# A change to a kernel

A Trainium2 kernel in Tile for eight cores. Each change is traced through the code before it is run; then its result is given, and at the end why.

## The inputs

From the reference program:

~~~python
kernel_name = 'mk_decoder_preln_d1_seqx_r8_05e152'
~~~

The reference program's inputs, by name, type and shape, before any split over the cores:

~~~text
x: bfloat16 [32, 128, 128]
ctx_1024: bfloat16 [32, 128, 128]
L0_attn_w_qkv: bfloat16 [384, 128]
L0_attn_w_out: bfloat16 [128, 128]
L0_xattn_Wq: bfloat16 [128, 128]
L0_xattn_bq: bfloat16 [128]
L0_xattn_Wk: bfloat16 [128, 128]
L0_xattn_bk: bfloat16 [128]
L0_xattn_Wv: bfloat16 [128, 128]
L0_xattn_bv: bfloat16 [128]
L0_xattn_Wo: bfloat16 [128, 128]
L0_xattn_bo: bfloat16 [128]
L0_ffn_gate_w: bfloat16 [128, 8]
L0_ffn_w1: bfloat16 [8, 128, 512]
L0_ffn_w2: bfloat16 [8, 512, 128]
~~~

## The kernel

This version passes the check below. Lines that stand in the diff are not repeated here, as marked.

~~~python
import numpy as np
import ml_dtypes
# ... lines 3 to 8 stand in the diff
AX = mybir.AxisListType
# ... lines 10 to 25 stand in the diff
    self_gen = np.where((d >= 0) & (d < 32), 0.0, NEG)
    self_first = np.where((d >= 0) & (d < 32) & (ko >= 32), 0.0, NEG)
# ... lines 28 to 240 stand in the diff
            S.copy(out=ctxT[:, :, 32:160], in_=pc[:, 0:512].rearrange("p (b t) -> p b t", b=4))
            pk = mt()
            for b in range(4):
                T.matmul(pk[:, b * 128:b * 128 + 128], lhsT=wT[:, 7, :], rhs=ctxT[:, b, 32:160], start=True, stop=True)
# ... lines 245 to 358 stand in the diff
~~~

## The check

Each version is built for the chip and then run in the instruction-level simulator with its race detector on. The run must end, and the outputs must be finite and agree with the reference within bounds. A version can fail by a data race, a semaphore race, a deadlock, NaN or inf, wrong values, a read of memory that it has not written, or a refusal by the build. The simulator fills memory that was never written with NaN and refuses most reads of bytes that still belong to an earlier tile. Tile gives a tile its slot at its first write; tiles of one tag take their slots in the order in which the code first writes them, while other ready work may be reordered; a deadlock over slots is found when the kernel is built. The race detector takes semaphore waits and drains, with what follows from them, as order. Queue order serves between TensorE's matmuls and transposes, except in the row-tile case below; on another engine it does not order a compute instruction's write after an earlier compute instruction's read, whatever the distance. It also counts as data races, when nothing orders them, two engines on one PSUM bank and 32-partition quadrant, reads included; two matmuls from different row tiles of one tiling mode into one bank and quadrant; and two Pool instructions in which different Q7 cores both read or both write the same 16 partitions, the cores being counted from each operand's start partition. A wait on an engine's compute instruction covers its earlier compute instructions. Most reads of SBUF or PSUM bytes last written under another tensor's name are refused, padding included.

## Change 1, to the kernel above

~~~diff
--- before.py
+++ after.py
@@ -3,6 +3,7 @@
 from concourse import mybir
 F32 = mybir.dt.float32
 BF = mybir.dt.bfloat16
+I32 = mybir.dt.int32
 U32 = mybir.dt.uint32
 AF = mybir.ActivationFunctionType
 ALU = mybir.AluOpType
@@ -10,16 +11,16 @@
 NEG = -1.0e30
 SCALE = float(1.0 / np.sqrt(8.0))
 EPS = 1e-5
+REC_LO, REC_HI = 1.0e-25, 1.0e25
 def input_shard_spec():
     s = (("core_a", "core_b", "hbm"), None, None)
     return {"x": s, "ctx_1024": s}
 def _constants():
     i = np.arange(128)
     ident = np.eye(128, dtype=np.float32)
+    j = np.arange(128)
     perm = np.zeros((128, 128), np.float32)
-    j = np.arange(128)
     perm[8 * (j // 8) + (j % 8 + 4) % 8, j] = 1.0
-    i32s = np.tile(np.eye(32, dtype=np.float32), (4, 1))
     qq = np.arange(32)[:, None]
     ko = np.arange(64)[None, :]
     d = qq + 32 - ko
@@ -28,213 +29,309 @@
     w = 15 - d
     cross_gen = np.where((w >= 0) & (w < 16), 0.0, NEG)
     cross_first = np.where((w >= 0) & (w < 16) & (w <= qq), 0.0, NEG)
-    masks = [np.tile(m, (4, 1)) for m in (self_gen, self_first, cross_gen, cross_first)]
+    def rows(m, r0=0):
+        z = np.zeros((128, m.shape[1]), np.float32)
+        z[r0:r0 + m.shape[0]] = m
+        return z
+    mk = []
+    for gen, first in ((self_gen, self_first), (cross_gen, cross_first)):
+        mk.append(rows(np.concatenate([first, gen], axis=1)))
+        mk.append(rows(np.concatenate([gen, gen], axis=1)))
     vmask = ((i % 32) // 8)[:, None] == np.arange(4)[None, :]
-    vm = np.repeat(vmask[:, :, None], 256, axis=2).astype(np.float32).reshape(128, 1024)
+    vm = np.repeat(vmask[:, :, None], 128, axis=2).astype(np.float32).reshape(128, 512)
+    ow = np.zeros((128, 160), np.float32)
+    ow[:, 32:] = 1.0
+    cba = [ident, perm, mk[0], mk[1], vm, mk[2], mk[3], ow]
     dx = ((i % 32)[:, None] == np.arange(32)[None, :]).astype(np.float32)
     dx = np.repeat(dx[:, :, None], 16, axis=2).reshape(128, 512)
-    ones = np.ones((128, 128), np.float32)
-    ow = np.zeros((128, 4, 160), np.float32)
-    ow[:, :, 32:] = 1.0
     lsel = [((i // 32)[:, None] == 2 * cc + (i // 64)[None, :]).astype(np.float32) for cc in range(2)]
-    cb = np.concatenate([ident, perm, i32s] + masks + [vm, dx, ones, ow.reshape(128, 640)] + lsel, axis=1)
+    s1l = np.zeros((128, 128), np.float32)
+    for q in range(128):
+        s1l[q % 32 + (32 if q < 32 else 0), q] = 1.0
+    s1r = [rows(np.concatenate([a, b], axis=0)) for a, b in ((self_gen, self_first), (cross_gen, cross_first))]
+    cbb = [dx] + lsel + [s1l] + s1r
     inv = 1.0 / 10000.0 ** (np.arange(0, 8, 2, dtype=np.float64) / 8)
     ang = np.arange(128)[None, :] * inv[(i % 4)][:, None]
     sgn = np.where(i % 8 < 4, -1.0, 1.0)[:, None]
     iota = np.tile(np.arange(8, dtype=np.float64), (128, 1))
     cf = np.concatenate([np.cos(ang), np.sin(ang) * sgn, iota], axis=1).astype(np.float32)
-    return cb.astype(ml_dtypes.bfloat16), cf
+    bf = ml_dtypes.bfloat16
+    return np.concatenate(cba, axis=1).astype(bf), np.concatenate(cbb, axis=1).astype(bf), cf
 def kernel(tc, ins, outs):
     nc = tc.nc
-    cb_np, cf_np = _constants()
-    NB = cb_np.shape[1]
-    cb_d = nc.inline_tensor(cb_np.view(np.uint8), name="cb").bitcast(BF)
+    cba_np, cbb_np, cf_np = _constants()
+    cba_d = nc.inline_tensor(cba_np.view(np.uint8), name="cba").bitcast(BF)
+    cbb_d = nc.inline_tensor(cbb_np.view(np.uint8), name="cbb").bitcast(BF)
     cf_d = nc.inline_tensor(cf_np, name="cf")
     V, S, T, G = nc.vector, nc.scalar, nc.tensor, nc.gpsimd
-    with tc.sbuf_pool(name="sb", bufs=1) as sb, tc.sbuf_pool(name="wk", bufs=2) as wk:
+    with tc.sbuf_pool(name="sb", bufs=1) as sb, tc.sbuf_pool(name="wk", bufs=3) as wk, \
+            tc.psum_pool(name="pX", bufs=1) as pX, tc.psum_pool(name="pS", bufs=2) as pS, \
+            tc.psum_pool(name="pM", bufs=3) as pM:
         x = sb.tile([128, 4, 128], BF, name="x")
         nc.sync.dma_start(out=x[:], in_=ins["x"].rearrange("b t c -> t b c"))
-        cb = sb.tile([128, NB], BF, name="cbt")
-        nc.scalar.dma_start(out=cb[:], in_=cb_d[:, :])
+        wn = sb.tile([128, 8, 128], BF, name="wn")
+        nc.scalar.dma_start(out=wn[:, 0:3, :], in_=ins["L0_attn_w_qkv"].rearrange("(g p) c -> p g c", p=128))
+        cba = sb.tile([128, cba_np.shape[1]], BF, name="cbat")
+        nc.sync.dma_start(out=cba[:, 0:512], in_=cba_d[:, 0:512])
+        nc.scalar.dma_start(out=cba[:, 512:], in_=cba_d[:, 512:])
         cf = sb.tile([128, 264], F32, name="cft")
         nc.sync.dma_start(out=cf[:], in_=cf_d[:, :])
-        wn = sb.tile([128, 8, 128], BF, name="wn")
-        nc.sync.dma_start(out=wn[:, 0:3, :], in_=ins["L0_attn_w_qkv"].rearrange("(g p) c -> p g c", p=128))
-        for k, nm in enumerate(["L0_attn_w_out", "L0_xattn_Wq", "L0_xattn_Wk", "L0_xattn_Wv", "L0_xattn_Wo"]):
-            (nc.scalar if k % 2 else nc.sync).dma_start(out=wn[:, 3 + k, :], in_=ins[nm][:, :])
         ctx = sb.tile([128, 4, 128], BF, name="ctx")
         nc.sync.dma_start(out=ctx[:], in_=ins["ctx_1024"].rearrange("b t c -> t b c"))
+        for k, nm in enumerate(["L0_attn_w_out", "L0_xattn_Wq", "L0_xattn_Wk", "L0_xattn_Wv", "L0_xattn_Wo"]):
+            nc.sync.dma_start(out=wn[:, 3 + k, :], in_=ins[nm][:, :])
         bqk = sb.tile([128, 2], BF, name="bqk")
-        nc.gpsimd.dma_start(out=bqk[:, 0:1], in_=ins["L0_xattn_bq"].rearrange("(c o) -> c o", o=1))
-        nc.gpsimd.dma_start(out=bqk[:, 1:2], in_=ins["L0_xattn_bk"].rearrange("(c o) -> c o", o=1))
-        bvo = sb.tile([1, 2, 128], BF, name="bvo")
-        nc.gpsimd.dma_start(out=bvo[:, 0, :], in_=ins["L0_xattn_bv"].rearrange("(o c) -> o c", o=1))
-        nc.gpsimd.dma_start(out=bvo[:, 1, :], in_=ins["L0_xattn_bo"].rearrange("(o c) -> o c", o=1))
+        nc.sync.dma_start(out=bqk[:, 0:1], in_=ins["L0_xattn_bq"].rearrange("(c o) -> c o", o=1))
+        nc.sync.dma_start(out=bqk[:, 1:2], in_=ins["L0_xattn_bk"].rearrange("(c o) -> c o", o=1))
+        bvo = sb.tile([128, 2, 128], BF, name="bvo")
+        V.memset(bvo[:], 0.0)
+        nc.sync.dma_start(out=bvo[0:1, 0, :], in_=ins["L0_xattn_bv"].rearrange("(o c) -> o c", o=1))
+        nc.sync.dma_start(out=bvo[0:1, 1, :], in_=ins["L0_xattn_bo"].rearrange("(o c) -> o c", o=1))
         gw = sb.tile([128, 8], BF, name="gw")
-        nc.gpsimd.dma_start(out=gw[:], in_=ins["L0_ffn_gate_w"][:, :])
+        nc.sync.dma_start(out=gw[:], in_=ins["L0_ffn_gate_w"][:, :])
         w1 = sb.tile([128, 8, 512], BF, name="w1")
         w2 = sb.tile([128, 8, 512], BF, name="w2")
         for e0 in range(0, 8, 2):
-            nc.gpsimd.dma_start(out=w1[:, e0:e0 + 2, :], in_=ins["L0_ffn_w1"][e0:e0 + 2].rearrange("e c f -> c e f"))
-            nc.gpsimd.dma_start(out=w2[:, e0:e0 + 2, :].rearrange("p e (k c) -> p e k c", k=4),
-                                in_=ins["L0_ffn_w2"][e0:e0 + 2].rearrange("e (p k) c -> p e k c", k=4))
-        o = 0
-        def take(n):
-            nonlocal o
-            a = cb[:, o:o + n]
-            o += n
-            return a
-        ident, perm, i32s = take(128), take(128), take(32)
-        m_self = (take(64), take(64))
-        m_cross = (take(64), take(64))
-        vm = take(1024)
-        dx = take(512).rearrange("p (q h) -> p q h", h=16)
-        ones = take(128)
-        ow = take(640).rearrange("p (b t) -> p b t", b=4)
-        lsel = (take(128), take(128))
+            nc.sync.dma_start(out=w1[:, e0:e0 + 2, :], in_=ins["L0_ffn_w1"][e0:e0 + 2].rearrange("e c f -> c e f"))
+            nc.sync.dma_start(out=w2[:, e0:e0 + 2, :].rearrange("p e (k c) -> p e k c", k=4),
+                              in_=ins["L0_ffn_w2"][e0:e0 + 2].rearrange("e (p k) c -> p e k c", k=4))
+        cbb = sb.tile([128, cbb_np.shape[1]], BF, name="cbbt")
+        nc.sync.dma_start(out=cbb[:], in_=cbb_d[:, :])
+        def splitter(t):
+            o = [0]
+            def take(n):
+                a = t[:, o[0]:o[0] + n]
+                o[0] += n
+                return a
+            return take
+        take = splitter(cba)
+        ident, perm = take(128), take(128)
+        mk_self = (take(128), take(128))
+        vm = take(512)
+        mk_cross = (take(128), take(128))
+        ow = take(160)
+        e32 = ident[:, 0:32]
+        takeb = splitter(cbb)
+        dx = takeb(512).rearrange("p (q h) -> p q h", h=16)
+        lsel = (takeb(128), takeb(128))
+        s1l = takeb(128)
+        s1r = (takeb(64), takeb(64))
         cosT, sinT, iota = cf[:, 0:128], cf[:, 128:256], cf[:, 256:264]
+        mhalf = sb.tile([128, 4], F32, name="mhalf")
+        G.memset(mhalf[:], -0.5)
         bqkf = sb.tile([128, 2], F32, name="bqkf")
-        V.tensor_copy(out=bqkf[:], in_=bqk[:])
-        mhalf = sb.tile([128, 2], F32, name="mhalf")
-        G.memset(mhalf[:], -0.5)
         wT = sb.tile([128, 10, 128], BF, name="wT")
         xnT = sb.tile([128, 4, 160], BF, name="xnT")
         ctxT = sb.tile([128, 4, 160], BF, name="ctxT")
         Ks = sb.tile([128, 4, 160], BF, name="Ks")
         Kc = sb.tile([128, 4, 160], BF, name="Kc")
-        for t in (xnT, ctxT, Ks, Kc):
+        for t in (xnT, Ks, ctxT, Kc):
             G.memset(t[:, :, 0:32], 0.0)
         Vws = sb.tile([128, 8, 16, 9], BF, name="Vws")
         Vwc = sb.tile([128, 8, 16, 9], BF, name="Vwc")
         for t in (Vws, Vwc):
             G.memset(t[:, :, :, 8:9], 1.0)
-        x1 = sb.tile([128, 4, 128], F32, name="x1")
-        x2 = sb.tile([128, 4, 128], F32, name="x2")
         xfT = sb.tile([128, 512], BF, name="xfT")
         cw = sb.tile([128, 4, 8], F32, name="cw")
         xo = sb.tile([128, 4, 128], BF, name="xo")
-        every = sb.tile([128, 8, 512], BF, name="every")
-        def layernorm(src, dst):
-            st = wk.tile([128, 2, 6], F32, name="st")
-            mv = wk.tile([128, 2, 2], F32, name="mv")
-            rs = wk.tile([128, 2], F32, name="rs")
-            for b in range(2):
-                V.bn_stats(out=st[:, b, :], in_=src[:, b, :])
-            for b in range(2):
-                V.bn_aggr(out=mv[:, b, :], in_=st[:, b, :])
+        every = sb.tile([128, 2, 8, 256], BF, name="every")
+        recs = sb.tile([128, 8, 16], F32, name="recs")
+        recm = sb.tile([128, 8, 16], F32, name="recm")
+        xres = pX.tile([128, 4, 128], F32, name="xres")
+        def st():
+            return pS.tile([128, 2, 512], F32, name="S", tag="S")
+        def mt():
+            return pM.tile([128, 512], F32, name="m", tag="m")
+        def mtb():
+            return pM.tile([128, 1024], BF, name="mb", tag="m")
+        def ln_stats(src, n):
+            s6 = wk.tile([128, n, 6], F32, name=f"s6_{n}")
+            mv = wk.tile([128, n, 2], F32, name=f"mv_{n}")
+            rs = wk.tile([128, n], F32, name=f"rs_{n}")
+            for b in range(n):
+                V.bn_stats(out=s6[:, b, :], in_=src[:, b, :])
+                V.bn_aggr(out=mv[:, b, :], in_=s6[:, b, :])
             G.tensor_scalar(out=rs[:], in0=mv[:, :, 1], scalar1=EPS, scalar2=None, op0=ALU.add)
-            G.tensor_tensor(out=rs[:], in0=rs[:], in1=mhalf[:], op=ALU.pow)
-            for b in range(2):
-                V.tensor_scalar(out=dst[:, b, :], in0=src[:, b, :], scalar1=mv[:, b, 0:1], scalar2=rs[:, b:b + 1],
-                                op0=ALU.subtract, op1=ALU.mult)
-        with tc.psum_pool(name="pS", bufs=1) as pS, tc.psum_pool(name="pM", bufs=4) as pM:
-            def mt():
-                return pM.tile([128, 512], F32, name="m", tag="m")
-            def mtb():
-                return pM.tile([128, 1024], BF, name="mb", tag="m")
-            def attention(p, Q, K, Vw, masks, On):
-                neg = wk.tile([128, 2, 4, 4], BF, name="neg")
-                S1 = pS.tile([128, 4, 512], F32, name="S1", tag="S")
+            G.tensor_tensor(out=rs[:], in0=rs[:], in1=mhalf[:, 0:n], op=ALU.pow)
+            return mv, rs
+        def normalized(src_b, mv, rs, b):
+            xn = wk.tile([128, 128], BF, name="xn")
+            V.tensor_scalar(out=xn[:], in0=src_b, scalar1=mv[:, b, 0:1], scalar2=rs[:, b:b + 1],
+                            op0=ALU.subtract, op1=ALU.mult)
+            px = mtb()
+            T.transpose(px[:, 0:128], xn[:], ident)
+            return px
+        last_exp = [None]
+        def attention(b, Q, K, Vw, mk, s1rx, rec, safe):
+            Rt = None
+            if safe:
+                neg = wk.tile([128, 4, 4], BF, name="neg", bufs=1)
+                S1 = st()
+                S1v = S1[:].rearrange("p j (g v k) -> p j g v k", g=2, v=4)
+                for j in range(2):
+                    T.matmul(S1[:, j, :], lhsT=s1l, rhs=s1rx.unsqueeze(1).to_broadcast([128, 8, 64]),
+                             start=True, stop=False, skip_group_check=True)
+                for g in range(2):
+                    if g:
+                        for j in range(2):
+                            T.matmul(S1[:, j, 0:128], lhsT=bvo[:, 0, :], rhs=ident if False else zero[:],
+                                     start=False, stop=False, skip_group_check=True)
+                    for j in range(2):
+                        r = 2 * g + j
+                        R = slice(32 * r, 32 * r + 32)
+                        for v in range(4):
+                            for qb in range(4):
+                                C = slice(32 * qb, 32 * qb + 32)
+                                T.matmul(S1v[C, j, g, v, :], lhsT=Q[R, v, C], rhs=K[R, b, 32 * qb:32 * qb + 64],
+                                         start=False, stop=True, skip_group_check=True)
+                V.tensor_reduce(out=neg[:].rearrange("p (g j) v -> p j g v", j=2), in_=S1v, axis=AX.X, op=ALU.max,
+                                negate=True)
+                Rt = wk.tile([128, 32, 16], BF, name="Rt", bufs=1)
+                V.tensor_tensor(out=Rt[:], in0=dx,
+                                in1=neg[:].rearrange("p r v -> p (r v)").unsqueeze(1).to_broadcast([128, 32, 16]),
+                                op=ALU.mult)
+            S2 = st()
+            S2v = S2[:].rearrange("p j (g c v q) -> p j g c v q", g=2, c=2, v=4)
+            for g in range(2):
+                for j in range(2):
+                    for c in range(2):
+                        T.matmul(S2v[:, j, g, c], lhsT=mk[c], rhs=e32.unsqueeze(1).to_broadcast([128, 4, 32]),
+                                 start=(g == 0 and c == 0), stop=False, skip_group_check=True)
                 for qb in range(4):
+                    for j in range(2):
+                        r = 2 * g + j
+                        R = slice(32 * r, 32 * r + 32)
+                        a, c = qb % 2, qb // 2
+                        T.matmul(S2v[64 * a:64 * a + 64, j, g, c], lhsT=K[R, b, 32 * qb:32 * qb + 64],
+                                 rhs=Q[R, :, 32 * qb:32 * qb + 32], start=False, stop=not safe, skip_group_check=True)
+            if safe:
+                for c in range(2):
                     for r in range(4):
-                        R = slice(32 * r, 32 * r + 32)
-                        C = slice(32 * qb, 32 * qb + 32)
-                        T.matmul(S1[C, r, :], lhsT=i32s[R, :],
-                                 rhs=masks[1 if qb == 0 else 0][R, :].unsqueeze(1).to_broadcast([32, 8, 64]),
-                                 start=True, stop=False, skip_group_check=True)
-                for bb in range(2):
-                    for v in range(4):
-                        for qb in range(4):
-                            for r in range(4):
-                                R = slice(32 * r, 32 * r + 32)
-                                C = slice(32 * qb, 32 * qb + 32)
-                                t0 = bb * 128 + 32 * qb
-                                T.matmul(S1[C, r, (bb * 4 + v) * 64:(bb * 4 + v) * 64 + 64], lhsT=Q[R, v, t0:t0 + 32],
-                                         rhs=K[R, 2 * p + bb, 32 * qb:32 * qb + 64],
-                                         start=False, stop=True, skip_group_check=True)
-                for bb in range(2):
-                    V.tensor_reduce(out=neg[:, bb, :, :],
-                                    in_=S1[:].rearrange("p r (b v k) -> p b r v k", b=2, v=4)[:, bb],
-                                    axis=AX.X, op=ALU.max, negate=True)
-                Rt = wk.tile([128, 2, 32, 16], BF, name="Rt")
-                for bb in range(2):
-                    V.tensor_tensor(out=Rt[:, bb], in0=dx,
-                                    in1=neg[:, bb].rearrange("p r v -> p (r v)").unsqueeze(1).to_broadcast([128, 32, 16]),
-                                    op=ALU.mult)
-                S2 = pS.tile([128, 4, 512], F32, name="S2", tag="S")
-                S2v = S2[:].rearrange("p r (c v q) -> p r c v q", c=4, v=4)
-                for r in range(4):
-                    R = slice(32 * r, 32 * r + 32)
-                    T.matmul(S2v[64:128, r].rearrange("p c v q -> p (c v) q"), lhsT=masks[0][R, :],
-                             rhs=i32s[R, :].unsqueeze(1).to_broadcast([32, 16, 32]),
-                             start=True, stop=False, skip_group_check=True)
-                for par in range(2):
-                    for r in range(4):
-                        R = slice(32 * r, 32 * r + 32)
-                        T.matmul(S2v[0:64, r].rearrange("p (d e) v q -> p e d (v q)", e=2)[:, par], lhsT=masks[1 - par][R, :],
-                                 rhs=i32s[R, :].unsqueeze(1).to_broadcast([32, 8, 32]),
-                                 start=(par == 0), stop=False, skip_group_check=True)
-                for bb in range(2):
-                    for qb in range(4):
-                        for r in range(4):
-                            R = slice(32 * r, 32 * r + 32)
-                            a, c = qb % 2, bb * 2 + qb // 2
-                            t0 = bb * 128 + 32 * qb
-                            T.matmul(S2v[64 * a:64 * a + 64, r, c], lhsT=K[R, 2 * p + bb, 32 * qb:32 * qb + 64],
-                                     rhs=Q[R, :, t0:t0 + 32], start=False, stop=False, skip_group_check=True)
-                for c in range(4):
-                    for r in range(4):
-                        T.matmul(S2v[:, r, c], lhsT=lsel[c % 2],
-                                 rhs=Rt[:, c // 2, :, 4 * r:4 * r + 4].rearrange("p q v -> p v q"),
+                        T.matmul(S2v[:, r % 2, r // 2, c], lhsT=lsel[c],
+                                 rhs=Rt[:, :, 4 * r:4 * r + 4].rearrange("p q v -> p v q"),
                                  start=False, stop=True, skip_group_check=True)
-                P = wk.tile([128, 4, 4, 4, 32], BF, name="P")
-                S.activation(out=P[:].rearrange("p r c v q -> p r (c v q)"), in_=S2[:], func=AF.Exp, scale=SCALE)
-                O = pM.tile([128, 2, 16, 9], F32, name="O", tag="m")
-                for bb in range(2):
-                    for h in range(16):
-                        r, v = h // 4, h % 4
-                        for qb in range(4):
-                            a, c = qb % 2, bb * 2 + qb // 2
-                            T.matmul(O[32 * qb:32 * qb + 32, bb, h, :], lhsT=P[64 * a:64 * a + 64, r, c, v, :],
-                                     rhs=Vw[64 * a:64 * a + 64, 4 * p + c, h, :], start=True, stop=True,
-                                     skip_group_check=True)
-                rec = wk.tile([128, 2, 16], F32, name="rec")
-                V.reciprocal(out=rec[:], in_=O[:, :, :, 8])
-                V.tensor_tensor(out=On[:].rearrange("p b (h d) -> p b h d", d=8), in0=O[:, :, :, 0:8],
-                                in1=rec[:].unsqueeze(3).to_broadcast([128, 2, 16, 8]), op=ALU.mult)
-            def out_proj(p, On, wo, bias, resid, dst):
-                ps = mtb()
-                for bb in range(2):
-                    T.transpose(ps[:, bb * 128:bb * 128 + 128], On[:, bb, :], ident)
-                OT = wk.tile([128, 256], BF, name="OT")
-                S.copy(out=OT[:], in_=ps[:, 0:256])
-                py = mt()
-                for bb in range(2):
-                    T.matmul(py[:, bb * 128:bb * 128 + 128], lhsT=OT[:, bb * 128:bb * 128 + 128], rhs=wo,
-                             start=True, stop=bias is None)
-                    if bias is not None:
-                        T.matmul(py[:, bb * 128:bb * 128 + 128], lhsT=ones[0:1, :], rhs=bias, start=False, stop=True)
-                V.tensor_tensor(out=dst, in0=py[:, 0:256].rearrange("p (b c) -> p b c", b=2), in1=resid, op=ALU.add)
-            pw = mtb()
-            for k, (s, idm) in enumerate([(0, ident), (1, ident), (0, perm), (1, perm), (2, ident)]):
-                T.transpose(pw[:, k * 128:k * 128 + 128], wn[:, s, :], idm)
-            S.copy(out=wT[:, 0:5, :].rearrange("p k c -> p (k c)"), in_=pw[:, 0:640])
+            P = wk.tile([128, 2, 2, 2, 4, 32], BF, name="P")
+            last_exp[0] = S.activation(out=P[:].rearrange("p j g c v q -> p j (g c v q)"), in_=S2[:], func=AF.Exp, scale=SCALE)
+            Om = mt()
+            O = Om[:, 0:144].rearrange("p (h d) -> p h d", d=9)
+            for h in range(16):
+                r, v = h // 4, h % 4
+                for qb in range(4):
+                    a, c = qb % 2, qb // 2
+                    T.matmul(O[32 * qb:32 * qb + 32, h, :], lhsT=P[64 * a:64 * a + 64, r % 2, r // 2, c, v, :],
+                             rhs=Vw[64 * a:64 * a + 64, 2 * b + c, h, :], start=True, stop=True, skip_group_check=True)
+            V.reciprocal(out=rec, in_=O[:, :, 8])
+            On = wk.tile([128, 128], BF, name="On")
+            V.tensor_tensor(out=On[:].rearrange("p (h d) -> p h d", d=8), in0=O[:, :, 0:8],
+                            in1=rec.unsqueeze(2).to_broadcast([128, 16, 8]), op=ALU.mult)
+            return On
+        def out_proj(b, On, wo, bias):
+            ps = mtb()
+            T.transpose(ps[:, 0:128], On[:], ident)
+            OT = wk.tile([128, 128], BF, name="OT")
+            S.copy(out=OT[:], in_=ps[:, 0:128])
+            if bias is not None:
+                T.matmul(xres[:, b, :], lhsT=ow[:, 32:160], rhs=bias, start=False, stop=False, skip_group_check=True)
+            T.matmul(xres[:, b, :], lhsT=OT[:], rhs=wo, start=False, stop=True, skip_group_check=True)
+        def vwin(bs, src, w, bias, Vw):
+            nb = len(bs)
+            pv = mt()
+            items = [(i, b, c, a) for i, b in enumerate(bs) for c in range(2) for a in range(2)]
+            for i, b, c, a in items:
+                q0 = 64 * c + 32 * a
+                o0 = (2 * i + c) * 128
+                T.matmul(pv[64 * a:64 * a + 64, o0:o0 + 128], lhsT=src[:, b, q0:q0 + 64], rhs=w,
+                         start=True, stop=bias is None, skip_group_check=True)
+                if bias is not None:
+                    T.matmul(pv[64 * a:64 * a + 64, o0:o0 + 128], lhsT=ow[:, q0:q0 + 64], rhs=bias,
+                             start=False, stop=True, skip_group_check=True)
+            S.copy(out=Vw[:, 2 * bs[0]:2 * bs[0] + 2 * nb, :, 0:8],
+                   in_=pv[:, 0:256 * nb].rearrange("p (c h d) -> p c h d", c=2 * nb, d=8))
+        def init_xres():
+            T.matmul(xres[:].rearrange("p b c -> p (b c)"), lhsT=ident, rhs=x[:].rearrange("p b c -> p (b c)"),
+                     start=True, stop=False, skip_group_check=True)
+        def self_attn(b, mv, rs, rec, safe):
+            px = normalized(x[:, b, :], mv, rs, b)
+            S.copy(out=xnT[:, b, 32:160], in_=px[:, 0:128])
+            pq = mt()
+            for j in range(4):
+                T.matmul(pq[:, j * 128:j * 128 + 128], lhsT=wT[:, j, :], rhs=xnT[:, b, 32:160], start=True, stop=True)
+            vwin([b], xnT, wT[:, 4, :], None, Vws)
+            t1 = wk.tile([128, 2, 128], BF, name="t1")
+            t2 = wk.tile([128, 2, 128], BF, name="t2")
+            V.tensor_tensor(out=t1[:], in0=pq[:, 0:256].rearrange("p (k t) -> p k t", k=2),
+                            in1=cosT.unsqueeze(1).to_broadcast([128, 2, 128]), op=ALU.mult)
+            V.tensor_tensor(out=t2[:], in0=pq[:, 256:512].rearrange("p (k t) -> p k t", k=2),
+                            in1=sinT.unsqueeze(1).to_broadcast([128, 2, 128]), op=ALU.mult)
+            qr = wk.tile([128, 128], BF, name="qr")
+            V.tensor_tensor(out=qr[:], in0=t1[:, 0, :], in1=t2[:, 0, :], op=ALU.add)
+            V.tensor_tensor(out=Ks[:, b, 32:160], in0=t1[:, 1, :], in1=t2[:, 1, :], op=ALU.add)
+            Q = wk.tile([128, 4, 128], BF, name="Q")
+            V.tensor_tensor(out=Q[:], in0=vm.rearrange("p (v t) -> p v t", v=4),
+                            in1=qr[:].unsqueeze(1).to_broadcast([128, 4, 128]), op=ALU.mult)
+            On = attention(b, Q, Ks, Vws, mk_self, s1r[0], rec, safe)
+            out_proj(b, On, wT[:, 5, :], None)
+        def cross_attn(b, rec, safe):
+            mv, rs = ln_stats(xres[:, b:b + 1, :], 1)
+            px = normalized(xres[:, b, :], mv, rs, 0)
+            xT = wk.tile([128, 128], BF, name="xT")
+            S.copy(out=xT[:], in_=px[:, 0:128])
+            pq = mt()
+            T.matmul(pq[:, 0:128], lhsT=wT[:, 6, :], rhs=xT[:], start=True, stop=True)
+            qr = wk.tile([128, 128], BF, name="qr")
+            V.tensor_scalar(out=qr[:], in0=pq[:, 0:128], scalar1=bqkf[:, 0:1], scalar2=None, op0=ALU.add)
+            Q = wk.tile([128, 4, 128], BF, name="Q")
+            V.tensor_tensor(out=Q[:], in0=vm.rearrange("p (v t) -> p v t", v=4),
+                            in1=qr[:].unsqueeze(1).to_broadcast([128, 4, 128]), op=ALU.mult)
+            On = attention(b, Q, Kc, Vwc, mk_cross, s1r[1], rec, safe)
+            out_proj(b, On, wT[:, 9, :], bvo[:, 1, :])
+        def ffn_in(b):
+            mv, rs = ln_stats(xres[:, b:b + 1, :], 1)
+            px = normalized(xres[:, b, :], mv, rs, 0)
+            S.copy(out=xfT[:, 128 * b:128 * b + 128], in_=px[:, 0:128])
+        def gate(p):
+            B = slice(2 * p, 2 * p + 2)
+            pg = mt()
+            for bb in range(2):
+                T.matmul(pg[:, bb * 8:bb * 8 + 8], lhsT=xfT[:, (2 * p + bb) * 128:(2 * p + bb) * 128 + 128], rhs=gw[:],
+                         start=True, stop=True)
+            lg = wk.tile([128, 2, 8], F32, name="lg")
+            V.tensor_copy(out=lg[:], in_=pg[:, 0:16].rearrange("p (b e) -> p b e", b=2))
+            m8 = wk.tile([128, 2, 8], F32, name="m8")
+            ix = wk.tile([128, 2, 8], U32, name="ix")
+            ixf = wk.tile([128, 2, 2], F32, name="ixf")
+            for bb in range(2):
+                V.max(out=m8[:, bb, :], in_=lg[:, bb, :])
+                V.max_index(out=ix[:, bb, :], in_max=m8[:, bb, :], in_values=lg[:, bb, :])
+            V.tensor_copy(out=ixf[:], in_=ix[:, :, 0:2])
+            df = wk.tile([128, 2], F32, name="df")
+            V.tensor_tensor(out=df[:], in0=m8[:, :, 0], in1=m8[:, :, 1], op=ALU.subtract)
+            th = wk.tile([128, 2], F32, name="th")
+            S.activation(out=th[:], in_=df[:], func=AF.Tanh, scale=0.5)
+            c12 = wk.tile([128, 2, 2], F32, name="c12")
+            V.tensor_scalar(out=c12[:, :, 0], in0=th[:], scalar1=0.5, scalar2=0.5, op0=ALU.mult, op1=ALU.add)
+            V.tensor_scalar(out=c12[:, :, 1], in0=th[:], scalar1=-0.5, scalar2=0.5, op0=ALU.mult, op1=ALU.add)
+            u = wk.tile([128, 2, 2, 8], F32, name="u")
+            for bb in range(2):
+                for k in range(2):
+                    V.tensor_scalar(out=u[:, k, bb, :], in0=iota, scalar1=ixf[:, bb, k:k + 1], scalar2=c12[:, bb, k:k + 1],
+                                    op0=ALU.is_equal, op1=ALU.mult)
+            V.tensor_tensor(out=cw[:, B, :], in0=u[:, 0], in1=u[:, 1], op=ALU.add)
+        zero = sb.tile([128, 128], BF, name="zero")
+        G.memset(zero[:], 0.0)
+        init_xres()
+        mv0, rs0 = ln_stats(x[:], 4)
+        pw = mtb()
+        for k, (s, idm) in enumerate([(0, ident), (1, ident), (0, perm), (1, perm), (2, ident)]):
+            T.transpose(pw[:, k * 128:k * 128 + 128], wn[:, s, :], idm)
+        S.copy(out=wT[:, 0:5, :].rearrange("p k c -> p (k c)"), in_=pw[:, 0:640])
+        def rest_of_weights():
             pw2 = mtb()
             for k in range(5):
                 T.transpose(pw2[:, k * 128:k * 128 + 128], wn[:, 3 + k, :], ident)
-            S.copy(out=wT[:, 5:10, :].rearrange("p k c -> p (k c)"), in_=pw2[:, 0:640])
-            def vwin(p, src, w, bias, Vw, ssl):
-                pv = mt()
-                for c in range(4):
-                    b, d = 2 * p + c // 2, c % 2
-                    for a in range(2):
-                        q0 = 64 * d + 32 * a
-                        T.matmul(pv[64 * a:64 * a + 64, c * 128:c * 128 + 128], lhsT=src[:, b, q0:q0 + 64], rhs=w,
-                                 start=True, stop=bias is None, skip_group_check=True)
-                        if bias is not None:
-                            T.matmul(pv[64 * a:64 * a + 64, c * 128:c * 128 + 128], lhsT=ow[0:1, b, q0:q0 + 64], rhs=bias,
-                                     start=False, stop=True, skip_group_check=True)
-                S.copy(out=Vw[:, 4 * p:4 * p + 4, :, 0:8], in_=pv[:].rearrange("p (c h d) -> p c h d", c=4, d=8))
+            V.tensor_copy(out=wT[:, 5:10, :].rearrange("p k c -> p (k c)"), in_=pw2[:, 0:640])
+            V.tensor_copy(out=bqkf[:], in_=bqk[:])
+        def context_kv():
             pc = mtb()
             for b in range(4):
                 T.transpose(pc[:, b * 128:b * 128 + 128], ctx[:, b, :], ident)
@@ -245,114 +342,100 @@
             S.activation(out=Kc[:, :, 32:160], in_=pk[:].rearrange("p (b t) -> p b t", b=4), func=AF.Identity,
                          bias=bqkf[:, 1:2], scale=1.0)
             for p in range(2):
-                vwin(p, ctxT, wT[:, 8, :], bvo[0:1, 0, :], Vwc, None)
-            for p in range(2):
+                vwin([2 * p, 2 * p + 1], ctxT, wT[:, 8, :], bvo[:, 0, :], Vwc)
+        for b in range(4):
+            self_attn(b, mv0, rs0, recs[:, b, :], False)
+            if b == 0:
+                rest_of_weights()
+            if b == 1:
+                context_kv()
+        for b in range(4):
+            cross_attn(b, recs[:, 4 + b, :], False)
+        exp_done = last_exp[0]
+        for b in range(4):
+            ffn_in(b)
+            if b % 2:
+                gate(b // 2)
+        mm = wk.tile([128, 2], F32, name="mm", bufs=1)
+        bad = wk.tile([128, 2], BF, name="bad", bufs=1)
+        V.tensor_reduce(out=mm[:, 0:1], in_=recs[:].rearrange("p a h -> p (a h)"), axis=AX.X, op=ALU.max)
+        V.tensor_reduce(out=mm[:, 1:2], in_=recs[:].rearrange("p a h -> p (a h)"), axis=AX.X, op=ALU.min)
+        V.tensor_scalar(out=bad[:, 0:1], in0=mm[:, 0:1], scalar1=REC_HI, scalar2=None, op0=ALU.is_gt)
+        V.tensor_scalar(out=bad[:, 1:2], in0=mm[:, 1:2], scalar1=REC_LO, scalar2=None, op0=ALU.is_lt)
+        pf = mt()
+        for k in range(2):
+            T.matmul(pf[0:1, 0:1], lhsT=bad[:, k:k + 1], rhs=ow[:, 32:33], start=(k == 0), stop=(k == 1))
+        flag = wk.tile([1, 1], I32, name="flag", bufs=1)
+        V.tensor_copy(out=flag[:], in_=pf[0:1, 0:1])
+        steps = [(p, e) for p in range(2) for e in range(8)]
+        Hs, hTs = {}, {}
+        def up(i, H=None):
+            p, e = steps[i]
+            if H is None:
+                H = st()
+            Hs[i] = H
+            Hv = H[:].rearrange("p j (k t) -> p (j k) t", k=2)
+            w1v = w1[:, e, :].rearrange("p (f k) -> p k f", k=4)
+            for k in range(4):
+                T.matmul(Hv[:, k, :], lhsT=w1v[:, k, :], rhs=xfT[:, 256 * p:256 * p + 256], start=True, stop=True)
+        def act(i, hT=None):
+            if hT is None:
+                hT = wk.tile([128, 4, 256], BF, name="hT")
+            hTs[i] = hT
+            g = S.activation(out=hT[:], in_=Hs[i][:].rearrange("p j (k t) -> p (j k) t", k=2), func=AF.Gelu)
+            return g
+        def down(i):
+            p, e = steps[i]
+            hT = hTs[i]
+            Y = mt()
+            Yv = Y[:, 0:256].rearrange("p (b c) -> p b c", b=2)
+            for bb in range(2):
+                for k in range(4):
+                    T.matmul(Yv[:, bb, :], lhsT=hT[:, k, bb * 128:bb * 128 + 128], rhs=w2[:, e, k * 128:k * 128 + 128],
+                             start=(k == 0), stop=(k == 3))
+            ys = wk.tile([128, 2, 128], BF, name="ys")
+            V.tensor_tensor(out=ys[:], in0=Yv, in1=cw[:, 2 * p:2 * p + 2, e:e + 1].to_broadcast([128, 2, 128]), op=ALU.mult)
+            T.matmul(xres[:, 2 * p:2 * p + 2, :].rearrange("p b c -> p (b c)"), lhsT=ident,
+                     rhs=ys[:].rearrange("p b c -> p (b c)"), start=False, stop=True, skip_group_check=True)
+        up(0)
+        up(1)
+        g0 = act(0)
+        dep = mybir.DependencyInfo(mybir.DependencyClass.NoSync, mybir.DependencyReason.DATA)
+        tc.add_manual_dep(g0.ins, exp_done.ins.name, dep, reason="keep the table sets apart")
+        act(1)
+        up(2)
+        unsafe = nc.values_load(flag[0:1, 0:1], min_val=0, max_val=256)
+        with tc.If(unsafe != 0):
+            init_xres()
+            for b in range(4):
+                self_attn(b, mv0, rs0, recm[:, b, :], True)
+                cross_attn(b, recm[:, 4 + b, :], True)
+                ffn_in(b)
+                if b % 2:
+                    gate(b // 2)
+            up(0)
+            act(0, hTs[0])
+            up(1)
+            act(1, hTs[1])
+            up(2, Hs[2])
+        for i in range(2, 16):
+            act(i)
+            if i + 1 < 16:
+                up(i + 1)
+            down(i - 2)
+            if i == 15:
+                down(14)
+                down(15)
+            if i - 2 in (7,) or i == 15:
+                p = 0 if i != 15 else 1
                 B = slice(2 * p, 2 * p + 2)
-                xn = wk.tile([128, 2, 128], BF, name="xn")
-                layernorm(x[:, B, :], xn)
-                px = mtb()
+                V.tensor_copy(out=xo[:, B, :], in_=xres[:, B, :])
+                ev = every[:, p]
+                with tc.collective(replica_groups=[list(range(8))], shared_outs=[ev], sems=1) as cc:
+                    (recv,) = cc.sems
+                    cc.remote_dma_broadcast_einops(ev, xo[:, B, :].rearrange("p b c -> p (b c)"), remote_sem=recv,
+                                                   repeat="R p f -> S p R f")
+                    cc.wait_inc(recv, 16, acquire=[ev])
                 for bb in range(2):
-                    T.transpose(px[:, bb * 128:bb * 128 + 128], xn[:, bb, :], ident)
-                S.copy(out=xnT[:, B, 32:160], in_=px[:, 0:256].rearrange("p (b t) -> p b t", b=2))
-                pq, pp = mt(), mt()
-                for dst, o2 in ((pq, 0), (pp, 2)):
-                    for j in range(2):
-                        T.matmul(dst[:, j * 256:j * 256 + 256], lhsT=wT[:, o2 + j, :], rhs=xnT[:, B, 32:160],
-                                 start=True, stop=True)
-                vwin(p, xnT, wT[:, 4, :], None, Vws, None)
-                t1 = wk.tile([128, 4, 128], BF, name="t1")
-                t2 = wk.tile([128, 4, 128], BF, name="t2")
-                V.tensor_tensor(out=t1[:], in0=pq[:].rearrange("p (k t) -> p k t", k=4),
-                                in1=cosT.unsqueeze(1).to_broadcast([128, 4, 128]), op=ALU.mult)
-                V.tensor_tensor(out=t2[:], in0=pp[:].rearrange("p (k t) -> p k t", k=4),
-                                in1=sinT.unsqueeze(1).to_broadcast([128, 4, 128]), op=ALU.mult)
-                V.tensor_tensor(out=Ks[:, B, 32:160], in0=t1[:, 2:4, :], in1=t2[:, 2:4, :], op=ALU.add)
-                qr = wk.tile([128, 256], BF, name="qr")
-                V.tensor_tensor(out=qr[:].rearrange("p (b t) -> p b t", b=2), in0=t1[:, 0:2, :], in1=t2[:, 0:2, :], op=ALU.add)
-                Q = wk.tile([128, 4, 256], BF, name="Q")
-                V.tensor_tensor(out=Q[:], in0=vm.rearrange("p (v t) -> p v t", v=4),
-                                in1=qr[:].unsqueeze(1).to_broadcast([128, 4, 256]), op=ALU.mult)
-                On = wk.tile([128, 2, 128], BF, name="On")
-                attention(p, Q, Ks, Vws, m_self, On)
-                out_proj(p, On, wT[:, 5, :], None, x[:, B, :], x1[:, B, :])
-            for p in range(2):
-                B = slice(2 * p, 2 * p + 2)
-                xn = wk.tile([128, 2, 128], BF, name="xn")
-                layernorm(x1[:, B, :], xn)
-                px = mtb()
-                for bb in range(2):
-                    T.transpose(px[:, bb * 128:bb * 128 + 128], xn[:, bb, :], ident)
-                xT = wk.tile([128, 256], BF, name="xT")
-                S.copy(out=xT[:], in_=px[:, 0:256])
-                pq = mt()
-                T.matmul(pq[:, 0:256], lhsT=wT[:, 6, :], rhs=xT[:], start=True, stop=True)
-                qr = wk.tile([128, 256], BF, name="qr")
-                V.tensor_scalar(out=qr[:], in0=pq[:, 0:256], scalar1=bqkf[:, 0:1], scalar2=None, op0=ALU.add)
-                Q = wk.tile([128, 4, 256], BF, name="Q")
-                V.tensor_tensor(out=Q[:], in0=vm.rearrange("p (v t) -> p v t", v=4),
-                                in1=qr[:].unsqueeze(1).to_broadcast([128, 4, 256]), op=ALU.mult)
-                On = wk.tile([128, 2, 128], BF, name="On")
-                attention(p, Q, Kc, Vwc, m_cross, On)
-                out_proj(p, On, wT[:, 9, :], bvo[0:1, 1, :], x1[:, B, :], x2[:, B, :])
-            for p in range(2):
-                B = slice(2 * p, 2 * p + 2)
-                xn = wk.tile([128, 2, 128], BF, name="xn")
-                layernorm(x2[:, B, :], xn)
-                px = mtb()
-                for bb in range(2):
-                    T.transpose(px[:, bb * 128:bb * 128 + 128], xn[:, bb, :], ident)
-                S.copy(out=xfT[:, 256 * p:256 * p + 256], in_=px[:, 0:256])
-                pg = mt()
-                for bb in range(2):
-                    T.matmul(pg[:, bb * 8:bb * 8 + 8], lhsT=xfT[:, (2 * p + bb) * 128:(2 * p + bb) * 128 + 128], rhs=gw[:],
-                             start=True, stop=True)
-                lg = wk.tile([128, 2, 8], F32, name="lg")
-                V.tensor_copy(out=lg[:], in_=pg[:, 0:16].rearrange("p (b e) -> p b e", b=2))
-                m8 = wk.tile([128, 2, 8], F32, name="m8")
-                ix = wk.tile([128, 2, 8], U32, name="ix")
-                ixf = wk.tile([128, 2, 2], F32, name="ixf")
-                for bb in range(2):
-                    V.max(out=m8[:, bb, :], in_=lg[:, bb, :])
-                    V.max_index(out=ix[:, bb, :], in_max=m8[:, bb, :], in_values=lg[:, bb, :])
-                V.tensor_copy(out=ixf[:], in_=ix[:, :, 0:2])
-                df = wk.tile([128, 2], F32, name="df")
-                V.tensor_tensor(out=df[:], in0=m8[:, :, 0], in1=m8[:, :, 1], op=ALU.subtract)
-                th = wk.tile([128, 2], F32, name="th")
-                S.activation(out=th[:], in_=df[:], func=AF.Tanh, scale=0.5)
-                c12 = wk.tile([128, 2, 2], F32, name="c12")
-                V.tensor_scalar(out=c12[:, :, 0], in0=th[:], scalar1=0.5, scalar2=0.5, op0=ALU.mult, op1=ALU.add)
-                V.tensor_scalar(out=c12[:, :, 1], in0=th[:], scalar1=-0.5, scalar2=0.5, op0=ALU.mult, op1=ALU.add)
-                u = wk.tile([128, 2, 8], F32, name="u")
-                for bb in range(2):
-                    V.tensor_scalar(out=u[:, bb, :], in0=iota, scalar1=ixf[:, bb, 0:1], scalar2=c12[:, bb, 0:1],
-                                    op0=ALU.is_equal, op1=ALU.mult)
-                    V.tensor_scalar(out=cw[:, 2 * p + bb, :], in0=iota, scalar1=ixf[:, bb, 1:2], scalar2=c12[:, bb, 1:2],
-                                    op0=ALU.is_equal, op1=ALU.mult)
-                V.tensor_tensor(out=cw[:, B, :], in0=cw[:, B, :], in1=u[:], op=ALU.add)
-        with tc.psum_pool(name="pH", bufs=2) as pH, tc.psum_pool(name="pY", bufs=2) as pY, tc.psum_pool(name="pA", bufs=2) as pA:
-            for p in range(2):
-                B = slice(2 * p, 2 * p + 2)
-                acc = pA.tile([128, 2, 128], F32, name="acc")
-                for e in range(8):
-                    H = pH.tile([128, 4, 256], F32, name="H")
-                    w1v = w1[:, e, :].rearrange("p (f k) -> p k f", k=4)
-                    for k in range(4):
-                        T.matmul(H[:, k, :], lhsT=w1v[:, k, :], rhs=xfT[:, 256 * p:256 * p + 256], start=True, stop=True)
-                    hT = wk.tile([128, 4, 256], BF, name="hT")
-                    S.activation(out=hT[:], in_=H[:], func=AF.Gelu)
-                    Y = pY.tile([128, 2, 128], F32, name="Y")
-                    for bb in range(2):
-                        for k in range(4):
-                            T.matmul(Y[:, bb, :], lhsT=hT[:, k, bb * 128:bb * 128 + 128], rhs=w2[:, e, k * 128:k * 128 + 128],
-                                     start=(k == 0), stop=(k == 3))
-                    ys = wk.tile([128, 2, 128], BF, name="ys")
-                    V.tensor_tensor(out=ys[:], in0=Y[:], in1=cw[:, B, e:e + 1].to_broadcast([128, 2, 128]), op=ALU.mult)
-                    T.matmul(acc[:].rearrange("p b c -> p (b c)"), lhsT=ident, rhs=ys[:].rearrange("p b c -> p (b c)"),
-                             start=(e == 0), stop=(e == 7))
-                V.tensor_tensor(out=xo[:, B, :], in0=acc[:], in1=x2[:, B, :], op=ALU.add)
-        with tc.collective(replica_groups=[list(range(8))], shared_outs=[every[:]], sems=1) as cc:
-            (recv,) = cc.sems
-            cc.remote_dma_broadcast_einops(every[:], xo[:].rearrange("p b c -> p (b c)"), remote_sem=recv, repeat="R p f -> S p R f")
-            cc.wait_inc(recv, 16, acquire=[every[:]])
-        nc.sync.dma_start(out=outs[0].rearrange("(r b) t c -> t r b c", r=8),
-                          in_=every[:].rearrange("p r (b c) -> p r b c", b=4))
+                    nc.sync.dma_start(out=outs[0].rearrange("(r b) t c -> b t r c", b=4)[2 * p + bb],
+                                      in_=ev.rearrange("p r (b c) -> b p r c", b=2)[bb])
~~~

### Trace

1. The diff in order, without judgement.
- Constants: one `cb` becomes `cba` (ident, perm, four masks, `vm`, `ow`) and `cbb` (`dx`, `lsel`, `s1l`, `s1r`); `vm` shrinks to 512 columns and `ow` to `[128, 160]`.
- Pools: `wk` goes to 3 buffers; PSUM pools `pX` (1), `pS` (2), `pM` (3) last for the whole kernel.
- Loads: the gpsimd DMAs move to `nc.sync`; `bvo` becomes 128 rows with a memset.
- `xres` in PSUM replaces `x1`, `x2` and `acc`.
- `attention` works per batch, without max subtraction unless `safe`; row tiles share banks with `g`.
- `rest_of_weights` and `context_kv` become functions, called inside the self-attention loop.
- A flag, `nc.values_load` and `tc.If` guard a safe recomputation.
- The FFN is pipelined by `up`, `act`, `down`; the output goes by two collectives over `every[:, p]`.

2. Constants. `cba` widths are 128+128+128+128+512+128+128+160 = 1440; the two DMAs cover 0:512 and 512:1440. `take` reads ident, perm, `mk_self`, `vm`, `mk_cross`, `ow` in the order of `cba = [ident, perm, mk[0], mk[1], vm, mk[2], mk[3], ow]`. `cbb` is 512+256+128+128 = 1024, read in order. In `attention`, `lhsT=mk[c]` with `rhs=e32` gives out[m, v, q] = mk[q, m]. For c=0, rows 0-63 get `first` (qb=0) and rows 64-127 get `gen` (qb=1); for c=1 both get `gen`. The layout agrees.

3. PSUM space. `xres` is 4 x 128 fp32 = 2 KiB, one bank; `S` is `[128, 2, 512]`, two banks times two slots; `m` is one bank times three. 1+4+3 = 8 banks, exactly the eight in the Trainium skill's "PSUM" page. No excess.

4. Row tiles in `S2`. Do two row tiles meet in one bank? With r = 2g+j, g=0 uses rows 0 in bank j=0 and rows 32 in bank j=1; g=1 uses rows 64 and 96 in those same banks. Between them the code writes full-height masks for g=1: `T.matmul(S2v[:, j, g, c], lhsT=mk[c], ...)` into both banks. In code order the 32-row tiles of g=0 and g=1 are separated by 128-row matmuls. `start=(g == 0 and c == 0)` clears each bank once; the other mask writes find clear bits and overwrite. In `O`, qb 0 and 2 use row tile 0, qb 1 and 3 row tile 64, each in its own quadrant. No fault visible here, given queue order on the bank.

5. `xres`. `init_xres` uses `start=True` over all 512 columns, and every other write uses `start=False`, so it adds. VectorE reads share the bank with TensorE writes for other batches, but they lie within one tensor, whose same-bank pairs of engines are serialized. `bn_stats` and `tensor_scalar` have only one PSUM tensor input. Closed.

6. Weights, first trip of the self loop. Who writes `wT`? Before the loop:
`S.copy(out=wT[:, 0:5, :].rearrange("p k c -> p (k c)"), in_=pw[:, 0:640])`
This writes indices 0, 1, 2, 3, 4 only. The other writer is in `rest_of_weights`:
`V.tensor_copy(out=wT[:, 5:10, :].rearrange("p k c -> p (k c)"), in_=pw2[:, 0:640])`

7. Who reads them in trip b=0? `self_attn(0, ...)` reads `wT[:, j, :]` for j=0..3 and `wT[:, 4, :]` in `vwin`: all written. It then ends with
`out_proj(b, On, wT[:, 5, :], None)`
which issues `T.matmul(xres[:, b, :], lhsT=OT[:], rhs=wo, start=False, stop=True, ...)` with `wo = wT[:, 5, :]`. Is index 5 written by then? The loop is
`self_attn(b, mv0, rs0, recs[:, b, :], False)` then `if b == 0: rest_of_weights()`.
The call that writes index 5 comes after the call that reads it.

8. Could scheduling put the copy first? Dependencies come from the access history in trace order. The matmul's read is recorded first, so the copy into 5:10 is a write after a read and must follow that matmul. The reorder freedom covers only independent ready work. The old code called for `pw2` and its copy to `wT[:, 5:10, :]` before any attention, so calling that block only after `self_attn(0, ...)` is what loses the order. `wT` comes from `sb` with `bufs=1` and its own name, and no line preloads it. The bytes of index 5 are therefore unwritten at the b=0 output projection, on every schedule.

9. Consequence. The matmul into `xres[:, 0, :]` reads unwritten bytes, filled with NaN in the simulator. Trips b=1, 2, 3 read `wT[:, 5, :]` after the copy and are in order. If the read went through, batch 0 would carry the damage to `cross_attn(0)`, `recs`, the gate and the output. The safe branch could only recompute afterwards, and the read itself has already taken place.

10. Other reads after their writers. `context_kv` runs after b=1, hence after `bqkf` and `wT[:, 7, :]`, `wT[:, 8, :]`; `cross_attn` runs after all of it. `bvo` has its memset and then the row-0 DMAs, so full-height bias matmuls with `ow` add row 0 only. `zero` is memset before the first `attention` call. Pads of `xnT`, `Ks`, `ctxT`, `Kc` and the ones columns of `Vws`, `Vwc` are memset. Only index 5 is early.

11. Slots. `up(0)`, `up(1)` take both `S` slots; `act(0)` frees one for `up(2)`, and `act(1)` the other. Inside the `If`, H2 stays live, leaving one slot: S1 is released by `tensor_reduce`, then S2, then released by the exp; `up(0)`, `act(0)`, `up(1)`, `act(1)` follow one at a time, and `up(2, Hs[2])` rewrites the held tile. `hT` has three slots: act(2) takes the third, and act(3) follows `down(0)`. No cycle.

12. Flag and output. `pf[0:1, 0:1]` sums two 128-long products, at most 256, matching `max_val=256`. The first collective follows `down(7)` at i=9; the second follows `down(15)`. `ev` slices are disjoint, and the output index `2 * p + bb` matches `r*4 + b`. Whether two collectives share a semaphore is not shown; it cannot be met before the b=0 projection.

13. Weighing. The certain fault is the read of `wT[:, 5, :]` in the first `out_proj`, before its only writer in `rest_of_weights`. It holds on every schedule and comes early in the run. The forecast is a read of never-written memory.

Verdict before the run: it reads memory that it has not written, or goes out of bounds (chance of passing: 3 in 100).

### Result

The version failed with a data race.

~~~text
concourse.bass_interp.WorkerRaceCondition: Worker process crashed during simulation: 1 (exit code 1), 2 (exit code 1), 3 (exit code 1), 4 (exit code 1), 5 (exit code 1), 6 (exit code 1), 7 (exit code 1), 8 (exit code 1)
Worker 1 raised bass_rust.PsumBankConflict: PSUM bank conflict (core 0): PE WRITE(S_217) and the earlier PE WRITE(S_217) both use PSUM bank 1, partitions 0-31, and nothing orders them: the earlier instruction is PE instruction #56 and engine PE is only synchronized with PE instructions through #38. PSUM collision: two Tensor Engine matmuls from different row tiles (stationary operands at SBUF partitions 0 and 64, tiling mode 32x64) write the same PSUM bank quadrant (partitions 0-63 and 0-63) without ordering. The PE array runs different row tiles of one tiling mode concurrently; on trn2 this i [cut]
Prior Instruction I-226 :  PE Matmult out=[dt.float32@S_217_set+128:[[1024, 64], [1, 128]]] in=[dt.bfloat16@Q_215_set+64:[[512, 32], [128, 4], [1, 32]], dt.bfloat16@Ks_152_set+64:[[640, 32], [1, 64]]] start_tensor_calc=False stop_tensor_calc=True tile_size=(32, 64) tile_position=(0, 0) ldweights=False  layer=timed_kernel
Current Instruction I-234 :  PE Matmult out=[dt.float32@S_217_set+256:[[1024, 64], [1, 128]]] in=[dt.bfloat16@Q_215_set+32768:[[512, 32], [128, 4], [1, 32]], dt.bfloat16@Ks_152_set+40960:[[640, 32], [1, 64]]] start_tensor_calc=False stop_tensor_calc=True tile_size=(32, 64) tile_position=(64, 0) ldweights=False  layer=timed_kernel
Prior Instruction Traceback:
File "kernel.py", line 347, in kernel
self_attn(b, mv0, rs0, recs[:, b, :], False)
File "kernel.py", line 272, in self_attn
On = attention(b, Q, Ks, Vws, mk_self, s1r[0], rec, safe)
File "kernel.py", line 205, in attention
T.matmul(S2v[64 * a:64 * a + 64, j, g, c], lhsT=K[R, b, 32 * qb:32 * qb + 64]
~~~

## Trying a fix

The message names two TensorE writes of `S_217`, I-226 (row tile 0) and I-234 (row tile 64), both mode 32x64, in bank 1; its text is cut. In `S2v`, offset +128 is j=0, g=0, c=1 (qb=2), and +256 is j=0, g=1, c=0 (qb=0). Since `r = 2 * g + j`, rows r=0 and r=2 share bank j=0, as r=1 and r=3 share j=1. The four full-height masks between them are I-230 to I-233, and queue order through them is no wait. The line `S2 = st()`, one two-bank tile for four row tiles, set this off; `S1` has the same slip, with its `zero` matmuls. Each g needs its own tile, separated by reader and slot; four banks at once would not fit beside the live `H`. Step 6 to 8's early `wT[:, 5, :]` is mended too.

~~~diff
--- before.py
+++ after.py
@@ -167,14 +167,10 @@
             if safe:
                 neg = wk.tile([128, 4, 4], BF, name="neg", bufs=1)
-                S1 = st()
-                S1v = S1[:].rearrange("p j (g v k) -> p j g v k", g=2, v=4)
-                for j in range(2):
-                    T.matmul(S1[:, j, :], lhsT=s1l, rhs=s1rx.unsqueeze(1).to_broadcast([128, 8, 64]),
-                             start=True, stop=False, skip_group_check=True)
                 for g in range(2):
-                    if g:
-                        for j in range(2):
-                            T.matmul(S1[:, j, 0:128], lhsT=bvo[:, 0, :], rhs=ident if False else zero[:],
-                                     start=False, stop=False, skip_group_check=True)
+                    S1 = st()
+                    S1v = S1[:, :, 0:256].rearrange("p j (v k) -> p j v k", v=4)
+                    for j in range(2):
+                        T.matmul(S1[:, j, 0:256], lhsT=s1l, rhs=s1rx.unsqueeze(1).to_broadcast([128, 4, 64]),
+                                 start=True, stop=False, skip_group_check=True)
                     for j in range(2):
                         r = 2 * g + j
@@ -183,19 +179,19 @@
                             for qb in range(4):
                                 C = slice(32 * qb, 32 * qb + 32)
-                                T.matmul(S1v[C, j, g, v, :], lhsT=Q[R, v, C], rhs=K[R, b, 32 * qb:32 * qb + 64],
+                                T.matmul(S1v[C, j, v, :], lhsT=Q[R, v, C], rhs=K[R, b, 32 * qb:32 * qb + 64],
                                          start=False, stop=True, skip_group_check=True)
-                V.tensor_reduce(out=neg[:].rearrange("p (g j) v -> p j g v", j=2), in_=S1v, axis=AX.X, op=ALU.max,
-                                negate=True)
+                    V.tensor_reduce(out=neg[:, 2 * g:2 * g + 2, :], in_=S1v, axis=AX.X, op=ALU.max, negate=True)
                 Rt = wk.tile([128, 32, 16], BF, name="Rt", bufs=1)
                 V.tensor_tensor(out=Rt[:], in0=dx,
                                 in1=neg[:].rearrange("p r v -> p (r v)").unsqueeze(1).to_broadcast([128, 32, 16]),
                                 op=ALU.mult)
-            S2 = st()
-            S2v = S2[:].rearrange("p j (g c v q) -> p j g c v q", g=2, c=2, v=4)
+            P = wk.tile([128, 2, 2, 2, 4, 32], BF, name="P")
             for g in range(2):
+                S2 = st()
+                S2v = S2[:, :, 0:256].rearrange("p j (c v q) -> p j c v q", c=2, v=4)
                 for j in range(2):
                     for c in range(2):
-                        T.matmul(S2v[:, j, g, c], lhsT=mk[c], rhs=e32.unsqueeze(1).to_broadcast([128, 4, 32]),
-                                 start=(g == 0 and c == 0), stop=False, skip_group_check=True)
+                        T.matmul(S2v[:, j, c], lhsT=mk[c], rhs=e32.unsqueeze(1).to_broadcast([128, 4, 32]),
+                                 start=(c == 0), stop=False, skip_group_check=True)
                 for qb in range(4):
                     for j in range(2):
@@ -203,14 +199,15 @@
                         R = slice(32 * r, 32 * r + 32)
                         a, c = qb % 2, qb // 2
-                        T.matmul(S2v[64 * a:64 * a + 64, j, g, c], lhsT=K[R, b, 32 * qb:32 * qb + 64],
+                        T.matmul(S2v[64 * a:64 * a + 64, j, c], lhsT=K[R, b, 32 * qb:32 * qb + 64],
                                  rhs=Q[R, :, 32 * qb:32 * qb + 32], start=False, stop=not safe, skip_group_check=True)
-            if safe:
-                for c in range(2):
-                    for r in range(4):
-                        T.matmul(S2v[:, r % 2, r // 2, c], lhsT=lsel[c],
-                                 rhs=Rt[:, :, 4 * r:4 * r + 4].rearrange("p q v -> p v q"),
-                                 start=False, stop=True, skip_group_check=True)
-            P = wk.tile([128, 2, 2, 2, 4, 32], BF, name="P")
-            last_exp[0] = S.activation(out=P[:].rearrange("p j g c v q -> p j (g c v q)"), in_=S2[:], func=AF.Exp, scale=SCALE)
+                if safe:
+                    for c in range(2):
+                        for j in range(2):
+                            r = 2 * g + j
+                            T.matmul(S2v[:, j, c], lhsT=lsel[c],
+                                     rhs=Rt[:, :, 4 * r:4 * r + 4].rearrange("p q v -> p v q"),
+                                     start=False, stop=True, skip_group_check=True)
+                last_exp[0] = S.activation(out=P[:, :, g].rearrange("p j c v q -> p j (c v q)"), in_=S2[:, :, 0:256],
+                                           func=AF.Exp, scale=SCALE)
             Om = mt()
             O = Om[:, 0:144].rearrange("p (h d) -> p h d", d=9)
@@ -318,6 +315,4 @@
                                     op0=ALU.is_equal, op1=ALU.mult)
             V.tensor_tensor(out=cw[:, B, :], in0=u[:, 0], in1=u[:, 1], op=ALU.add)
-        zero = sb.tile([128, 128], BF, name="zero")
-        G.memset(zero[:], 0.0)
         init_xres()
         mv0, rs0 = ln_stats(x[:], 4)
@@ -344,8 +339,7 @@
             for p in range(2):
                 vwin([2 * p, 2 * p + 1], ctxT, wT[:, 8, :], bvo[:, 0, :], Vwc)
+        rest_of_weights()
         for b in range(4):
             self_attn(b, mv0, rs0, recs[:, b, :], False)
-            if b == 0:
-                rest_of_weights()
             if b == 1:
                 context_kv()
~~~

Each bank of an `S` tile now takes one row tile beside full-height matmuls. A reused slot is written only after the exp, the max reduction or the Gelu that read it, and that reader waited for the earlier matmuls. The pools still total eight banks. In the `If`, `Hs[2]` holds one slot and the g passes take the other in turn, so no cycle forms. Index 5 of `wT` is written first. The two collectives remain the main unproved risk. Chance of passing: 72 in 100.

The patched version passed the check.

The run confirms that the patched version passes, not that it behaves so on a chip, where it was not run. The patch cures the fault: each `S` tile meets one row tile per bank, and slot reuse waits for its reader. It gives up the single exp and reduce: each attention now asks for one `S2` tile per g, and a safe one for an `S1` tile per g as well. The `S1` split and the earlier `rest_of_weights()` were not tested alone, and nothing printed shows whether the run entered the `If` block, where the `S1` matmuls stand.

## Why change 1 failed

The deciding rule stands in the check: queue order serves between TensorE's matmuls and transposes, "except in the row-tile case below". Two row tiles of one tiling mode in one bank and quadrant need a semaphore wait or a drain, and the full-height mask matmuls queued between them supply neither. Before the change each r had its own bank, through `S2v[64 * a:64 * a + 64, r, c]` and `S1[C, r, ...]`, so no two row tiles of a score tile shared one.

The second fault falls under the rule on unwritten memory: dependencies follow the order of the code, so a writer traced after its reader cannot serve it. The earlier kernel filled `wT[:, 5:10, :]` before any attention.

The Trainium skill's "PSUM" page calls simultaneous writes from different row tiles of one tiling mode into one bank and quadrant a real collision. Whether full-height matmuls in between keep them apart on a chip was not tried.

The trace in hindsight. Step 4 went wrong. It found the pair, rows 0 and 64 in one bank, then closed with "No fault visible here, given queue order on the bank". It assumed that the full-height mask matmuls separate the row tiles. Step 3's bank count is right, but `S` has two banks for four row tiles, which should have raised the question again.

Steps 6 to 8 found a second fault in the code: `wT[:, 5, :]` is read by the b=0 `out_proj` before `rest_of_weights` writes it. The patched version calls `rest_of_weights()` before the loop; the effect of the early read alone was not run. Step 13 ranked it first, although the scores of the same first trip come before that projection. Step 11 followed the slots of the `safe` branch's `S1` but passed over its banks, which had the same sharing through `S1v[C, j, g, v, :]`.

To carry over. When a change packs the outputs of several row tiles into fewer PSUM banks, list row tile, tiling mode, bank and quadrant for each matmul, and look for a semaphore wait or a drain, or an order that follows from one, between different row tiles of one tiling mode in one bank and quadrant; full-height matmuls queued between them did not count for the checker.
